# Shortening the start-up loads and the closing output stage of a hand-scheduled conditional-matmul and attention kernel

A Trainium2 kernel in raw Bass, reviewed for correctness before it was run.

## The reference

~~~python
import numpy as np
import jax
import jax.numpy as jnp
def _softmax(x, axis=-1):
    return jax.nn.softmax(x, axis=axis)
def _gelu(x):
    return jax.nn.gelu(x, approximate=True)
def _silu(x):
    return jax.nn.silu(x)
def _sigmoid(x):
    return jax.nn.sigmoid(x)
def _layernorm(x, axis=-1, eps=1e-05):
    m = jnp.mean(x, axis=axis, keepdims=True)
    v = jnp.var(x, axis=axis, keepdims=True)
    return (x - m) / jnp.sqrt(v + eps)
def _scatter_add(tgt, idx, src, axis=0):
    return tgt.at[idx].add(src)
def _segment_sum(src, seg, n):
    return jax.ops.segment_sum(src, seg, n)
kernel_name = 'mk_cond_resid_d2_seqx_r2_36115d'
def setup_inputs(seed: int=0):
    np.random.seed(seed)
    _w = jnp.asarray
    def _rec_inputs():
        import jax
        import jax.numpy as jnp
        _rk = jax.random.key(seed)
        x = -7.109e-05 + 0.9999 * jax.random.normal(jax.random.fold_in(_rk, 1), (32, 128, 1024), jnp.float32)
        _lenS = 128 - jax.random.randint(jax.random.fold_in(_rk, 7), (32,), 0, max(1, 128 // 4) + 1, jnp.int32)
        _lenS2 = 128 - jax.random.randint(jax.random.fold_in(_rk, 8), (32,), 0, max(1, 128 // 4) + 1, jnp.int32)
        itok_B_1_198 = jax.random.randint(jax.random.fold_in(_rk, 11), (32,), 1, 199, jnp.int32)
        cond_1 = jax.random.uniform(jax.random.fold_in(_rk, 12), (32, 1), jnp.float32, 0.0, 1.37214)
        return (x, itok_B_1_198, cond_1)
    x, itok_B_1_198, cond_1 = _rec_inputs()
    def _L0_cond_setup():
        import jax, jax.numpy as jnp
        import numpy as np
        B, C, T = (128, 128, 1024)
        S, D = (200, 128)
        key = jax.random.key(seed)
        k1, k2, k3 = jax.random.split(key, 3)
        x = jax.random.normal(k1, (B, C, T), dtype=jnp.float32)
        conditions = jax.random.randint(k2, (B,), 0, S, dtype=jnp.int64)
        weights = jax.random.normal(k3, (S, C, D), dtype=jnp.float32) / jnp.sqrt(jnp.float32(C))
        return {'x': x, 'conditions': conditions, 'weights': weights}
    _L0_cond_all = _L0_cond_setup()
    _L0_cond_in = {k: v for k, v in _L0_cond_all.items() if k in ('weights',)}
    del _L0_cond_all
    def _L1_cond_setup():
        import jax, jax.numpy as jnp
        import numpy as np
        B, S, D_MODEL, NHEAD = (4, 1024, 1024, 16)
        HEAD_DIM = D_MODEL // NHEAD
        key = jax.random.key(seed)
        ks = jax.random.split(key, 6)
        scale = 1.0 / np.sqrt(D_MODEL)
        return {'hidden_states': jax.random.normal(ks[0], (B, S, D_MODEL), dtype=jnp.float32), 'attention_precision': jax.random.uniform(ks[1], (B, 1, 1), dtype=jnp.float32, minval=0.5, maxval=2.0), 'Wq': jax.random.normal(ks[2], (D_MODEL, D_MODEL), dtype=jnp.float32) * scale, 'Wk': jax.random.normal(ks[3], (D_MODEL, D_MODEL), dtype=jnp.float32) * scale, 'Wv': jax.random.normal(ks[4], (D_MODEL, D_MODEL), dtype=jnp.float32) * scale, 'Wo': jax.random.normal(ks[5], (D_MODEL, D_MODEL), dtype=jnp.float32) * scale}
    _L1_cond_all = _L1_cond_setup()
    _L1_cond_in = {k: v for k, v in _L1_cond_all.items() if k in ('Wq', 'Wk', 'Wv', 'Wo')}
    del _L1_cond_all
    return {'x': x, 'itok_B_1_198': itok_B_1_198, 'cond_1': cond_1, 'L0_cond_weights': _L0_cond_in['weights'], 'L1_cond_Wq': _L1_cond_in['Wq'], 'L1_cond_Wk': _L1_cond_in['Wk'], 'L1_cond_Wv': _L1_cond_in['Wv'], 'L1_cond_Wo': _L1_cond_in['Wo']}
def reference(x, itok_B_1_198, cond_1, L0_cond_weights, L1_cond_Wq, L1_cond_Wk, L1_cond_Wv, L1_cond_Wo):
    import jax
    import jax.numpy as jnp
    def _L0_cond_ref(x, conditions, weights):
        import jax, jax.numpy as jnp
        import numpy as np
        B, C, T = (128, 128, 1024)
        S, D = (200, 128)
        w = weights[conditions]
        return jnp.einsum('bct,bcd->bdt', x, w)
    def _L1_cond_ref(hidden_states, attention_precision, Wq, Wk, Wv, Wo):
        import jax, jax.numpy as jnp
        import numpy as np
        B, S, D_MODEL, NHEAD = (4, 1024, 1024, 16)
        HEAD_DIM = D_MODEL // NHEAD
        b, s, _ = hidden_states.shape
        def proj(x, W):
            y = jnp.einsum('bsd,ed->bse', x, W)
            return y.reshape(b, s, NHEAD, HEAD_DIM).transpose(0, 2, 1, 3)
        q = proj(hidden_states, Wq)
        k = proj(hidden_states, Wk)
        v = proj(hidden_states, Wv)
        beta = jnp.minimum(attention_precision, 4.0)[:, None]
        q = q * beta
        scores = jnp.einsum('bhqd,bhkd->bhqk', q, k) / np.sqrt(HEAD_DIM)
        causal = jnp.tril(jnp.ones((s, s), dtype=bool))
        scores = jnp.where(causal, scores, jnp.finfo(scores.dtype).min)
        attn = jax.nn.softmax(scores, axis=-1)
        out = jnp.einsum('bhqk,bhkd->bhqd', attn, v)
        out = out.transpose(0, 2, 1, 3).reshape(b, s, D_MODEL)
        return jnp.einsum('bsd,ed->bse', out, Wo)
    x = x + _L0_cond_ref(x, itok_B_1_198, L0_cond_weights)
    x = x + _L1_cond_ref(x, cond_1[:, None, :], L1_cond_Wq, L1_cond_Wk, L1_cond_Wv, L1_cond_Wo)
    return x
_drawn_inputs = setup_inputs
def setup_inputs(seed=0):
    import zlib
    import numpy as np
    out = dict(_drawn_inputs(seed))
    spreads = {}
    factors = {}
    for name, (base, spread) in spreads.items():
        noise = np.random.default_rng([zlib.crc32(name.encode()), seed]).standard_normal(out[name].shape)
        drawn = base * np.exp(spread * noise) if base else spread * noise
        out[name] = jnp.asarray(drawn.astype(out[name].dtype))
    for name, factor in factors.items():
        out[name] = (out[name] * factor).astype(out[name].dtype)
    return out
~~~

## The kernel before

This version passed the check below.

Parts that the change does not touch are left out, as marked.

~~~python
from contextlib import ExitStack
import numpy as np
import concourse.bass as bass
from concourse import mybir
B, S, D, H, HD = 32, 128, 1024, 16, 64
GB = 4
NG = B // GB
T = GB * S
DC = D // 128
NC = 4
NW = 200
NEG = -3.0e38
NGRP = 2 * NG
STEPS = 64
PAIR = 28
NP = B // 2
T_SEV = 64
T_ATT = T_SEV + PAIR * (NP - 2)
T_END = T_ATT + NGRP * STEPS
N_OUT = GB * 2
T_PAIR = T_END + N_OUT * DC
NPAIR = (NG - 1) * GB // 2
T_OUT = T_PAIR + NPAIR * PAIR
TICK = 4
T_START = -14
X_BACK = 4 * 16
GROUP = (7, 0, 1, 2, 3, 4, 5, 6, 6, 7, 0, 1, 2, 3, 4, 5)
# ... lines 28 to 34 left out
def cond_attention(nc, x, idx, cond, w0, wq, wk, wv, wo, mask_d, ident_d, out):
    f32, f32r, i32 = mybir.dt.float32, mybir.dt.float32r, mybir.dt.int32
    ACT, ALU, AX = mybir.ActivationFunctionType, mybir.AluOpType, mybir.AxisListType.X
    pe, act, dve, pool, sp = nc.tensor, nc.scalar, nc.vector, nc.gpsimd, nc.sync
    x1_d = nc.dram_tensor("x1_scratch", [B, 128, D], f32).ap()
    xth_d = nc.dram_tensor("xth_scratch", [NG, 128, DC * T], f32).ap()
    xtl_d = nc.dram_tensor("xtl_scratch", [NG, 128, DC * T], f32).ap()
    v_d = nc.dram_tensor("v_scratch", [2, NG, 128, GB * 512], f32).ap()
    wh_d = nc.dram_tensor("wh_scratch", [2, 128, DC * 512], f32).ap()
    wl_d = nc.dram_tensor("wl_scratch", [2, 128, DC * 512], f32).ap()
    at_d = nc.dram_tensor("at_scratch", [NG, 128, DC * T], f32).ap()
    wo_d = nc.dram_tensor("wo_scratch", [8, 128, 4 * 512], f32).ap()
    woh_d = nc.dram_tensor("woh_scratch", [3, 128, 4 * 512], f32).ap()
    wol_d = nc.dram_tensor("wol_scratch", [3, 128, 4 * 512], f32).ap()
    with ExitStack() as ctx:
        def sb(name, shape, dt=f32, where=ctx):
            return where.enter_context(nc.sbuf_tensor("t_" + name, shape, dt))
        def pb(name):
            return ctx.enter_context(nc.psum_tensor("p_" + name, [128, 512], f32))
        def sem(name):
            return ctx.enter_context(nc.semaphore(name))
# ... lines 56 to 61 left out
        XH = [sb("XH0", [128, DC, T], f32r)]
        XL = [sb("XL0", [128, DC, T], f32r)]
        WSH, WSL = [None] * 7, [None] * 7
# ... lines 65 to 67 left out
        with ExitStack() as early:
            for n in range(3):
                slot(n, early)
            with nc.sbuf_tensor("t_W0a", [128, DC, 512], f32) as tile:
                W0 = [tile]
            slot(3, early)
        WH, WL, WX = [], [], []
        for n in range(2):
            WH.append(sb(f"WH{n}", [128, DC, 512], f32r))
            with nc.sbuf_tensor(f"t_WX{n}", [128, DC, 512], f32) as tile:
                WX.append(tile)
            WL.append(sb(f"WL{n}", [128, DC, 512], f32r))
        with ExitStack() as early:
            slot(4, early)
            with nc.sbuf_tensor("t_W0b", [128, DC, 512], f32) as tile:
# ... lines 83 to 88 left out
        with nc.sbuf_tensor("t_Y1", [128, DC, 256], f32) as tile:
            Y1 = tile
        with nc.sbuf_tensor("t_VV0", [128, GB, 8, 128], f32r) as tile:
            VV = [tile]
        VH = [sb("VH0", [128, GB, 512], f32r)]
        with nc.sbuf_tensor("t_R1", [128, 2, D], f32) as tile:
            R1 = tile
        VL = [sb("VL0", [128, GB, 512], f32r)]
        with ExitStack() as early:
            SH = sb("SH", [128, 4, 512], f32r, early)
            SL = sb("SL", [128, 4, 512], f32r, early)
        with ExitStack() as early:
            BH = sb("BH", [128, 4, 512], f32r, early)
            BL = sb("BL", [128, 4, 512], f32r, early)
        with nc.sbuf_tensor("t_VV1", [128, GB, 8, 128], f32r) as tile:
# ... lines 104 to 106 left out
        with ExitStack() as early:
            XR = sb("XR", [128, DC, 256], f32, early)
            with nc.sbuf_tensor("t_TS1", [128, 4, 512], f32) as tile:
                TS = [None, tile]
            GA = sb("GA", [128, 3, 512], f32, early)
            SUM = sb("SUM", [128, 3, 512], f32, early)
            VR = sb("VR", [128, 4, 512], f32, early)
            with nc.sbuf_tensor("t_TS0", [128, 4, 512], f32) as tile:
                TS[0] = tile
            XT = [sb("XT3", [128, D], f32, early)]
            PRH = sb("PRH", [128, 1024], f32r, early)
            XT = [sb(f"XT{n}", [128, D], f32, early) for n in range(3)] + XT
# ... lines 119 to 123 left out
        with nc.sbuf_tensor("t_VX", [128, GB, 512], f32) as tile:
            VX = tile
        WEH = sb("WEH", [128, 4, 512], f32r)
        with nc.sbuf_tensor("t_TB", [128, 4, 8, 32], f32) as tile:
            TB = tile
            with nc.sbuf_tensor("t_PT2", [128, GB, 256], f32) as tile:
                PT2 = tile
        WEL = sb("WEL", [128, 4, 512], f32r)
        PT = sb("PT", [128, GB, 256])
        xr = [sb(f"xr{n}", [128, D]) for n in range(2)]
        PP = sb("PP", [128, GB, 2, 128])
        with nc.sbuf_tensor("t_LATE", [128, 4, 512], f32) as tile:
            LATE = tile
        KH = sb("KH", [128, GB, 256], f32r)
        KL = sb("KL", [128, GB, 256], f32r)
        QH = sb("QH", [128, T], f32r)
        QL = sb("QL", [128, T], f32r)
        with nc.sbuf_tensor("t_PS", [128, 8, 2, 128], f32r) as tile:
            PS = tile
        PTH = sb("PTH", [128, GB, 256], f32r)
        PTL = sb("PTL", [128, GB, 256], f32r)
        AT = sb("AT", [128, 2, 2, 128])
        AC = sb("AC", [128, 2, 2, 128])
        with nc.sbuf_tensor("t_WR", [128, 2, 512], f32) as tile:
            WR = tile
        OH = sb("OH", [128, 512], f32r)
        OL = sb("OL", [128, 512], f32r)
        PJ = [pb(f"PJ{n}") for n in range(3)]
        SC = [pb("SC0"), pb("SC1")]
        PV2 = ctx.enter_context(nc.psum_tensor("p_PV", [128, 2, 512], f32))
        PV = [PV2[:, 0, :], PV2[:, 1, :]]
        LP = pb("LP")
# ... lines 156 to 241 left out
        TURNED = ((-64, -44, -33, (-19, -16.25), (-16.75, -14.5), (-14.75, -13), 9, 6.75), (-54, -34, -23, (-10, -8.75), (-8, -7), (-7, -5.5), 9, 6.75))
        FIRST_TURNED = {6: (-56, -36, -25, (-16, -13.5), (-14, -11.75), (-12, -10), 9, 6.75), 7: (-44, -26, -15, (-6.75, -5.5), (-5, -4), (-4, -2.5), 7, 6), 8: (-64, -44, -33, (-19, -16.25), (-16.75, -14.5), (-14.75, -13), 8, 5.75)}
# ... lines 244 to 261 left out
            l0_wi.put(t + q - 10.5, bb)
            l0_wh.put(t + q - wh_lead, bb)
            l0_wl.put(t + q - wh_lead + 0.75, bb)
            l0_back.put(t + back, bb)
            for h in range(2):
                l0_xh.put(t + q - xh_lead + 2.5 * h, (bb, h))
                l0_xl.put(t + q - xh_lead + 1 + 2.5 * h, (bb, h))
                l0_a.put(t + q + 3 * h, (bb, h))
                l0_x1.put(t + q + 3 * h + 0.75, (bb, h))
                l0_turn.put(t + turn[h], (bb, h))
                x_high.put(t + high[h], (bb, h))
                x_low.put(t + low[h], (bb, h))
        l0_wi.put(-8, 0)
        l0_wh.put(-6.5, 0)
        l0_wl.put(-6.75, 0)
        for h in range(2):
            l0_xh.put(-10 + h, (0, h))
            l0_xl.put(-9.5 + h, (0, h))
            l0_a.put(-5.5 + h, (0, h))
            l0_x1.put(-4 + h, (0, h))
            l0_b.put(-3 + h, (0, h))
            l0_X.put(-2 + 0.25 * h, (0, h))
            l0_XL.put(-1.5 + 0.25 * h, (0, h))
        for b in range(1, GB):
            plan_l0(b, 8 * b - 9)
# ... lines 287 to 334 left out
        for j in range(NGRP):
            t0 = T_ATT + STEPS * j
            for c in range(NC):
# ... lines 338 to 352 left out
                    sc_at.put(a + k, GB * n + u)
                    mask_at.put(a + 1 + 2 * k, GB * n + u)
                    exp_at.put(a + (2, 3, 4, 5)[u], GB * n + u)
                move_at.put(a + 10, n)
                for k in range(2):
                    P = 2 * n + k
                    recip_at.put(a + 4 + 2 * k, P)
                    norm_at.put(a + 4.25 + 2 * k, P)
                    turn_at.put(a + 7.5 + 1.5 * k, P)
                    last = n == 4 * NGRP - 1
                    half_at.put(a + (20 if last else 25.25) + 0.5 * k, P)
                    ptl_at.put(a + (20.75 if last else 26) + 1.5 * k, P)
                    v = a + (27.25 + 3.25 * k if last else 29 + 4.5 * k)
                    own = v + (1.75 if n >= 4 * NGRP - 2 else (1.75, 8.5)[k])
                    for z in range(2):
                        pv_at.put(v, 2 * P + z)
                    other_at.put(v + 0.75, P)
                    own_at.put(own, P)
                    at_at.put(own + (3.25 if P == 2 * (4 * NGRP - 1) - 1 else 1.25), P)
            if j and j != NG:
                for i in range(8):
                    X_load.put(t0 - STEPS + ((25.5, 41.5)[i // 4] if j in (1, NG + 1) else (9.5, 25.5, 41.5)[i // 3]), (j, i))
            for k in range(2):
                V_load.put(t0 + ((-11, 2.75)[k] if j == 0 else -38.5 + 16 * k if j == NG else -6.5), (j, k))
            for u in range(GB):
# ... lines 378 to 393 left out
        SUM_PLACE = (0, 1, 3, 2)
        RAW = (3, 4, 6, 5, 7)
        BY_DVE = (3, 4, 6, 7)
# ... lines 397 to 460 left out
        XHP, XLP = ([t[:].rearrange("p d t -> p (d t)").rearrange("p (b d t) -> p b d t", b=2, d=DC) for t in ts] for ts in (XH, XL))
# ... lines 462 to 482 left out
        T_PLACE = (0, 1, 3, 2)
        T_SLOT = (4, 3, 1, 5)
# ... lines 485 to 514 left out
        S_ORDER = (1, 2, 0, 3)
# ... lines 516 to 539 left out
        OPERAND = (0, 4, 1, 5, 3, 2, 6)
# ... lines 541 to 722 left out
        def pe_values(U):
            n, u, z = U // GB, U % GB, U % 2
            j, c = divmod(n, NC)
            P = U // 2
# ... lines 727 to 732 left out
            for h in range(2):
                moving = PS[:, 2 * u + h].rearrange("p a q -> p (a q)")
                mm = pe.matmul(PV2[:, z, 256 * h:256 * h + 256], VV[j % 2][:, u, 2 * c + h, :], moving, start=True, stop=True)
            mm.then_inc(pe_pv, 1)
        def pe_l0_a(bb, h):
            bank = l0_bank(bb, h)
            if bb < GB:
                if bb == 0 and h == 0:
# ... lines 741 to 745 left out
                    pe.wait_ge(l0_wl_done, 1)
                    pe.matmul(bank[:], wl[:], xh[0][:], start=False, stop=True).then_inc(pe_a, 1)
                    return
                pe.wait_ge(l0_wl_done, bb + 1)
# ... lines 750 to 752 left out
            else:
# ... lines 754 to 758 left out
                else:
                    pe.wait_ge(dve_X, l0_bank_before(bb, h))
                    if bb > GB and h == 1:
                        pe.wait_ge(dve_XR, raw_done(dve, bb - 1, 1))
            three(bank[:], wh[:], wl[:], xh[h][:], xl[h][:], True, True).then_inc(pe_a, 1)
        def pe_l0_b(bb, h):
            bank = l0_bank(bb, h)
# ... lines 766 to 768 left out
            for k in range(4):
                mm = pe.transpose(bank[:, k * 128:(k + 1) * 128], x1_half_of(bb, h)[:, k * 128:(k + 1) * 128], ident[:])
            mm.then_inc(pe_b, 1)
        def pe_out_step(tick):
            if tick < T_END * TICK or tick >= T_PAIR * TICK or tick % TICK:
# ... lines 774 to 801 left out
            if last:
                mm.then_inc(pe_o, 1)
        def pe_product(q, i):
            bank = p_bank(q, i)
# ... lines 806 to 808 left out
            if i in (2, 3, 5, 6):
                if i == 2:
                    pe.wait_ge(act_f, q + 1)
                else:
                    pe.wait_ge(dve_c, 6 * q + {3: 1, 5: 3, 6: 4}[i])
            elif q >= 2:
                pe.wait_ge(dve_c, 6 * (q - 2) + 6)
            elif q == 1:
                pe.wait_ge(dve_out, N_OUT)
            else:
                pe.wait_ge(dve_out, GB)
            if q == 0 and i in (1, 3, 4, 5):
                if i == 3:
                    pe.wait_ge(pool_O, 4)
                else:
                    pe.wait_ge(dve_O, wo_done({1: 6, 4: 4, 5: 7}[i], 3))
            for d in range(4):
                mm = three(bank[:], lh[:, d], ll[:, d], rh[:, d], rl[:, d], i in (0, 1, 4) and d == 0, d == 3, i in (2, 3, 5, 6))
            mm.then_inc(pe_R, 1)
        def pe_zeros(n):
            pe.wait_ge(pool_z, 1)
            for _ in range(n):
                pe.matmul(PJ[2][:], PRH[:, 0:128], PRH[:, 0:512], start=True, stop=True)
        def pe_program():
            pe_zeros(11)
            for tick in range(T_START * TICK, (T_OUT + 4) * TICK):
                for kind, item, d in step_at(tick):
                    pe_step(kind, item, d)
                for p, i, d in P_at(tick):
                    pe_v_step(p, i, d)
                pe_out_step(tick)
                for q, i in R_at(tick):
                    pe_product(q, i)
                for bb, h in l0_a(tick):
                    pe_l0_a(bb, h)
                    if bb == 0 and h == 1:
                        pe_zeros(1)
# ... lines 846 to 858 left out
        def act_X_half(bb, h):
# ... lines 860 to 866 left out
            if p >= 2 and h == 0 and b == 0:
                act.wait_ge(s_xt[p % 2], 32 * (p // 2))
            act.activation(x_place(XHP, bb, slice(h * 4, h * 4 + 4)), four(l0_bank(bb, h)[:]), ACT.Copy).then_inc(act_X, 1)
            if p < 2 or h:
                return
# ... lines 872 to 878 left out
        def act_x_high(bb, h):
# ... lines 880 to 886 left out
            if h == 0 and b == 0:
                act.wait_ge(s_xt[p % 2], 32 * (p // 2))
            act.activation(x_place(XHP, bb, slice(h * 4, h * 4 + 4)), raw_x(p, b, h), ACT.Copy).then_inc(act_X, 1)
        def act_sum_high(p, i):
            k, s = p - 2, S_ORDER[i]
# ... lines 892 to 897 left out
        def act_v_out(n):
# ... lines 899 to 905 left out
            if n >= 4:
                act.wait_ge(s_V[n % 4], 16 * (n // 4))
            act.activation(v_slot(n), bank[:], ACT.Copy).then_inc(act_v, 1)
        def act_load_wo(k):
            act.wait_ge(pe_k, 62 if k == 4 else 64)
            act.dma_start(wo_half(k, 1).rearrange("p d e -> p (d e)"), wo_d[k]).then_inc(l_O[k], 16)
        def act_wo_high(k, d):
            if d == 0:
                act.wait_ge(l_O[k], 16)
                if k == 3:
                    act.wait_ge(pool_vl, GB * NGRP)
                else:
                    act.wait_ge(pe_k, 62 if k == 4 else 64)
            act.activation(wo_tile(k)[0][:, d], wo_half(k, 1)[:, d], ACT.Copy).then_inc(act_O, 1)
        def act_program():
            for tick in range(T_START * TICK, (T_OUT + 4) * TICK):
                for bb in l0_wh(tick):
                    act.wait_ge(l0_wi_done, bb + 1)
                    if bb:
                        act.wait_ge(pe_a, 2 * bb)
                    act.activation(wh[:], wr[bb % 4][:], ACT.Copy).then_inc(act_wh, 1)
                for bb, h in l0_xh(tick):
                    act_x_halves(bb, h)
                for bb, h in l0_x1(tick):
                    act.wait_ge(pe_a, 2 * bb + h + 1)
                    if h == 0 and not turned_by_dve(bb):
                        if bb < GB:
                            act.wait_ge(dve_xl, 2 * bb + 2)
# ... lines 934 to 959 left out
                for wi in w_high(tick):
                    act.wait_ge(l_wv[wv_load(wi)], 16 if wi < DC else 32)
                    act.activation(wv_tile(wi)[0], W0[wi // 8][:, wi % 8, :], ACT.Copy).then_inc(act_w, 1)
                for c, i in T_high(tick):
                    act.wait_ge(dve_T, 4 * c + i + 1)
                    act.wait_ge(dve_w, 16)
                    act.activation(WSH[T_SLOT[i]][:, c, :], raw_wv(c)[T_PLACE[i]], ACT.Copy).then_inc(act_T, 1)
                for m in p_split(tick):
                    raw, high, low = qk_piece(m)
# ... lines 969 to 1060 left out
        def dve_X_half(bb, h):
# ... lines 1062 to 1067 left out
            else:
                dve.wait_ge(act_X, 2 * bb + h + 1)
            dve.tensor_tensor(x_place(XLP, bb, chunks), bank, x_place(XHP, bb, chunks).bitcast(f32), ALU.subtract).then_inc(dve_X, 1)
            if p < 2 or h == 0:
                return
            if p > 2 and b == 0:
                dve.wait_ge(pool_Z, 4 * (k - 1) + 4)
            elif p > 2:
                dve.wait_ge(pool_Z, 4 * (k - 1) + 1)
            dve.tensor_copy(raw_x(p, b, 1), bank).then_inc(dve_XR, 1)
        def dve_gather(p, i):
            k = p - 2
            dve.wait_ge(pe_P, 7 * k + (2, 4, 5, 6, 7)[i])
            bank = v_bank(p, (1, 3, 4, 5, 6)[i])[:]
            if i == 0:
                dve.wait_ge(act_r, k + 1)
                if k:
                    dve.wait_ge(dve_g, 5 * k)
                dve.tensor_tensor(GA[:, 1, :], bank, GA[:, 0, :], ALU.add).then_inc(dve_g, 1)
            elif i == 1:
                dve.tensor_tensor(GA[:, 2, :], bank, GA[:, 0, :], ALU.add).then_inc(dve_g, 1)
            else:
                n = 2 * GB + 4 * k + i - 1
                if i == 2:
                    dve.wait_ge(dve_g, 5 * k + 2)
                dve.wait_ge(s_V[n % 4], 16 * (n // 4))
                dve.tensor_tensor(v_slot(n), bank, GA[:, (2, 0, 1)[i - 2], :], ALU.add).then_inc(dve_g, 1)
        def dve_program():
            dve.wait_ge(l_ix, 16)
            dve.tensor_scalar(ix2[:], ix[:], 0, NW, ALU.is_lt, ALU.mult).then_inc(dve_ix, 1)
            dve.wait_ge(dve_ix, 1)
            dve.tensor_tensor(ix[:], ix[:], ix2[:], ALU.add).then_inc(dve_ix, 1)
            dve.wait_ge(dve_ix, 2)
            dve.tensor_scalar(ix2[:], ix[:], 0, NW - 1, ALU.max, ALU.min).then_inc(dve_ix, 1)
            for tick in range(T_START * TICK, (T_OUT + 4) * TICK):
                if tick == 60 * TICK:
# ... lines 1104 to 1110 left out
                if 0 in l0_wi(tick):
                    dve.wait_ge(l_w0[0], 16)
                    dve.wait_ge(l_ident, 16)
                    dve.tensor_tensor(wr[0][:], wr[0][:], ident[:], ALU.add).then_inc(l0_wi_done, 1)
                if 0 in l0_wl(tick):
                    dve.wait_ge(act_wh, 1)
# ... lines 1117 to 1134 left out
                    dve.wait_ge(act_S, 4 * (p - 2) + i + 1)
                    dve.tensor_tensor(four(SL[:, s, :]), x_sum(s), four(SH[:, s, :]).bitcast(f32), ALU.subtract).then_inc(dve_S, 1)
                for wi in w_low(tick):
                    high, low = wv_tile(wi)
                    dve.wait_ge(act_w, wi + 1)
                    dve.tensor_tensor(low, W0[wi // 8][:, wi % 8, :], high.bitcast(f32), ALU.subtract).then_inc(dve_w, 1)
                for c, i in T_add(tick):
                    left, right = ((1, 0), (3, 1), (3, 0), (2, 3))[i]
                    raw = raw_wv(c)
                    if i:
                        dve.wait_ge(dve_T, 4 * c + i)
                    else:
                        dve.wait_ge(l_T[c % 2], 64 * (c // 2 + 1))
                    dve.tensor_tensor(raw[T_PLACE[i]], raw[left], raw[right], ALU.subtract).then_inc(dve_T, 1)
                for c, i in T_low(tick):
                    dve.wait_ge(act_T, 4 * c + i + 1)
                    high, low = WSH[T_SLOT[i]][:, c, :], WSL[T_SLOT[i]][:, c, :]
                    dve.tensor_tensor(low, raw_wv(c)[T_PLACE[i]], high.bitcast(f32), ALU.subtract).then_inc(dve_TL, 1)
                for m in p_split(tick - TICK):
                    raw, high, low = qk_piece(m)
                    dve.wait_ge(act_p, m + 1)
                    dve.tensor_tensor(low, raw, high.bitcast(f32), ALU.subtract).then_inc(dve_p, 1)
                for n in kl_ev(tick):
                    pj = PJ[bank_of["k", n]][:].rearrange("p (b s) -> p b s", b=GB)
                    for h in range(2):
# ... lines 1160 to 1165 left out
                for U in mask_at(tick):
# ... lines 1167 to 1174 left out
                    dve.scalar_tensor_tensor(
                        out=PP[:, u], in0=SC[u // 2][:, 256 * (u % 2):256 * (u % 2) + 256].rearrange("p (h k) -> p h k", h=2), scalar=beta[:, bb:bb + 1],
                        in1=mask[:].unsqueeze(1).to_broadcast([128, 2, 128]), op0=ALU.mult, op1=ALU.add).then_inc(dve_s, 1)
                for U in mask_at(tick):
                    u = U % GB
                    dve.wait_ge(dve_s, U + 1)
                    dve.tensor_reduce(st[:, 0, u, :], PP[:, u], AX, ALU.max, negate=True).then_inc(dve_m, 1)
                for P in recip_at(tick):
                    u = 2 * (P % 2)
# ... lines 1184 to 1187 left out
                for P in own_at(tick):
# ... lines 1189 to 1194 left out
                    for h in range(2):
                        r = slice(64 * h, 64 * h + 64)
                        both = PV2[r, :, 256 * h:256 * h + 256].rearrange("p u (a q) -> p u q a", a=2)
                        dve.tensor_reduce(at_tile(P)[r], both, AX, ALU.add).then_inc(dve_M, 1)
                for c, k in O_split(tick - TICK):
                    dve.wait_ge(act_O, 3 * c + k + 1)
# ... lines 1201 to 1210 left out
                for q, i in c_at(tick):
                    dve.wait_ge(pe_R, 7 * q + i + 2)
                    bank = p_bank(q, i + 1)[:]
                    if i == 0:
# ... lines 1215 to 1217 left out
                        else:
                            dve.wait_ge(s_at[1], 16 * 64)
                        dve.tensor_tensor(LATE[:, 1, :], bank, LATE[:, 0, :], ALU.add).then_inc(dve_c, 1)
                    elif i == 2:
                        if q == 0:
                            dve.wait_ge(s_out[2], 32)
                        dve.tensor_tensor(LATE[:, 2, :], bank, LATE[:, 0, :], ALU.add).then_inc(dve_c, 1)
                    else:
                        b, half = {1: (0, 0), 3: (1, 1), 4: (1, 0), 5: (0, 1)}[i]
                        if i == 1:
                            dve.wait_ge(l_xp[q % 2], xp_loaded(q))
                        else:
                            dve.wait_ge(pool_x, 3 * q + {3: 3, 4: 1, 5: 2}[i])
                        dve.tensor_tensor(x1_half(q, b, half), bank, x1_half(q, b, half), ALU.add).then_inc(dve_c, 1)
                for o in o_evict(tick):
                    dve.wait_ge(pe_o, o + 1)
                    dve.wait_ge(l_x1[o % 4], 16 * (o // 4 + 1))
                    dve.tensor_tensor(out_tile(o), plain_bank(o)[:], out_tile(o), ALU.add).then_inc(dve_out, 1)
        def pool_x_sum(p, i):
            k = p - 2
            a11, a12, a21, a22 = raw_x(p, 0, 0), raw_x(p, 0, 1), raw_x(p, 1, 0), raw_x(p, 1, 1)
            if i == 0:
                wait_moved(pool, 2 * p + 1, 1)
                if k:
                    pool.wait_ge(dve_S, 4 * (k - 1) + 3)
                pool.tensor_tensor(x_sum(0), a21, a22, ALU.add).then_inc(pool_Z, 1)
            elif i == 1:
                pool.wait_ge(pool_Z, 4 * k + 1)
# ... lines 1246 to 1257 left out
        def pool_program():
            pool.memset(PRH[:].bitcast(f32), 0.0).then_inc(pool_z, 1)
            for tick in range(T_START * TICK, (T_OUT + 4) * TICK):
# ... lines 1261 to 1275 left out
                for bb in l0_wi(tick):
# ... lines 1277 to 1279 left out
                    if bb == 1:
                        pool.wait_ge(l_ident, 16)
                        pool.wait_ge(l0_wi_done, 1)
                    pool.tensor_tensor(wr[bb % 4][:], wr[bb % 4][:], ident[:], ALU.add).then_inc(l0_wi_done, 1)
                for bb in l0_wl(tick):
                    if bb == 0:
# ... lines 1286 to 1307 left out
                for P in at_at(tick):
                    pool.wait_ge(dve_M, 2 * P + 2)
                    pool.tensor_tensor(at_tile(P), at_tile(P), AC[:, P % 2], ALU.add).then_inc(pool_at, 1)
                for y in y_low(tick):
                    cols = slice(y * 128, (y + 1) * 128)
                    pool.wait_ge(act_Y, y + 1)
                    pool.tensor_tensor(XL[1][:, :, cols], y_piece(y), XH[1][:, :, cols].bitcast(f32), ALU.subtract).then_inc(pool_Y, 1)
                for c, k in O_add(tick):
                    left, right = ((1, 0), (3, 1), (3, 0), (2, 3))[k]
# ... lines 1317 to 1327 left out
                for q, i in S_add(tick):
                    (a11, a21), (a12, a22) = ([y_half(q, k)[:, :, b, :] for b in range(2)] for k in range(2))
                    if i == 0:
# ... lines 1331 to 1333 left out
                        else:
                            pool.wait_ge(s_O, 16 * 40)
                            pool.wait_ge(l_P, 160 * 64)
                        pool.tensor_tensor(sums(0), a21, a22, ALU.add).then_inc(pool_S, 1)
                    elif i == 1:
                        pool.wait_ge(pool_S, 4 * q + 1)
# ... lines 1340 to 1347 left out
                for q, i in x_at(tick):
# ... lines 1349 to 1352 left out
                    else:
                        pool.wait_ge(dve_c, 6 * q + (1, 3)[i - 1])
                    pool.tensor_tensor(x1_half(q, b, half), x1_half(q, b, half), LATE[:, i, :], ALU.add).then_inc(pool_x, 1)
        def sp_load_x(bb):
            old = x_prior(bb)
# ... lines 1358 to 1366 left out
        def sp_load_blocks(bb):
            sp.wait_ge(s_x1[x_slot(bb)], 16 * x_uses(bb))
            for j in range(4):
                src = x1_d[bb][:, 256 * j:256 * j + 256].rearrange("(i c) e -> c i e", c=32)
                to = x_tile(bb)[32 * j:32 * j + 32].rearrange("c (i e) -> c i e", i=4)
                sp.dma_start(to, src).then_inc(l_x[x_slot(bb)], 16)
        def sp_load_w0(bb):
            z = bb % 4
            if bb == 0:
                sp.wait_ge(dve_ix, 3)
            if bb >= 4:
                sp.wait_ge(l0_wl_done, bb - 3)
            r = sp.value_load(ix2[0:1, bb:bb + 1], min_val=0, max_val=NW - 1)
            sp.dma_start(wr[z][:], w0[bass.ds(r, 1), :, :].rearrange("o c d -> (o c) d")).then_inc(l_w0[z], 16)
        def sp_load_wv(wi):
            half, d = divmod(wi, DC)
            sp.dma_start(W0[half][:, d, :], wv[d * 128:(d + 1) * 128, half * 512:(half + 1) * 512]).then_inc(l_wv[wv_load(wi)], 16)
        def sp_load_sums(c):
            if c >= 2:
                sp.wait_ge(dve_TL, 4 * (c - 1))
            for place in range(4):
                r0, c0 = 512 * (place // 2) + 128 * c, 512 * (place % 2)
                sp.dma_start(raw_wv(c)[place], wv[r0:r0 + 128, c0:c0 + 512]).then_inc(l_T[c % 2], 16)
        def sp_store_X(p, low):
            g, b = divmod(p, 2)
            if low:
                sp.wait_ge(dve_X, 4 * p + 4)
            else:
                sp.wait_ge(act_X, 4 * p + 4)
            src = (XHP, XLP)[low][0][:, b].bitcast(f32).rearrange("p d t -> p (d t)")
            sp.dma_start((xth_d, xtl_d)[low][g][:, 2048 * b:2048 * b + 2048], src).then_inc(s_xt[b], 16)
        def sp_store_v(n):
            bb, half = v_piece(n)
            g, b = divmod(bb, GB)
            k, i = divmod(n - 2 * GB, 4)
# ... lines 1402 to 1405 left out
            else:
                sp.wait_ge(dve_g, 5 * k + i + 2)
            sp.dma_start(v_d[half][g][:, b * 512:(b + 1) * 512], v_slot(n)).then_inc(s_V[n % 4], 16)
        def sp_load_qk(m):
            which, k = divmod(m - 16, 8)
# ... lines 1411 to 1416 left out
        def sp_store_qk(m):
# ... lines 1418 to 1420 left out
            sp.wait_ge(act_p, m + 1)
            sp.dma_start(wh_d[which][:, cols], high.bitcast(f32)).then_inc(s_p, 16)
            sp.wait_ge(dve_p, m + 1)
            sp.dma_start(wl_d[which][:, cols], low.bitcast(f32)).then_inc(s_p, 16)
        def qk_half(n, low, cells):
            return (wh_d, wl_d)[low][n - 2][:, 1024 * cells.start:1024 * cells.stop]
        def sp_load_W(n, part):
            cells = (slice(0, 1), slice(1, 2), slice(2, 4))[part]
            if n < 2:
                if part == 0:
                    sp.wait_ge(pe_P, 7 * (NP - 3) + 2 * n + 2)
                cols = slice(1024 * cells.start, 1024 * cells.stop)
                sp.dma_start(WX[n][:].rearrange("p d e -> p (d e)")[:, cols], (wq, wk)[n][0][:, cols]).then_inc(l_W[n][part], 16)
                return
            for low in range(2):
                if low == 0:
                    sp.wait_ge((pe_q, pe_k)[n - 2], 4 * NG - (3, 2, 0)[part])
                to = w_columns((WH, WL)[low][n % 2])[:, cells].bitcast(f32).rearrange("p c d e -> p (c d e)")
                sp.dma_start(to, qk_half(n, low, cells)).then_inc(l_W[n][part], 16)
        def sp_load_W1(n):
            if n == 0:
                sp.wait_ge(s_p, 32 * 16)
                sp.wait_ge(pe_k, 4 * (NG - 1))
            for low in range(2):
                to = first_columns((XH, XL)[low], n).bitcast(f32).rearrange("p d e -> p (d e)")
                sp.dma_start(to, qk_half(2 + n, low, slice(0, 1))).then_inc(l_W1, 16)
        def sp_load_X(j, i):
            z, g = x_at_(j), GROUP[j]
# ... lines 1449 to 1457 left out
            to = (XH, XL)[low][z][:].bitcast(f32).rearrange("p d t -> p (d t)")[:, cols]
            sp.dma_start(to, (xth_d, xtl_d)[low][g][:, cols]).then_inc((l_XH, l_XL)[low][z], 16)
        def sp_load_V(j, k):
            if j == 0:
# ... lines 1462 to 1466 left out
            cols = slice(1024 * k, 1024 * k + 1024)
            sp.dma_start(VX[:, 2 * k:2 * k + 2, :].rearrange("p u e -> p (u e)"), v_d[j // NG][GROUP[j]][:, cols]).then_inc(l_V[k], 16)
        def sp_load_x1(o):
            b, half = turns[o]
# ... lines 1471 to 1494 left out
        def sp_load_y(y):
# ... lines 1496 to 1501 left out
            sp.dma_start(y_piece(y), src).then_inc(l_y, 16)
        def sp_load_wo_rows(c, place):
            if place == 0:
                if c == 0:
# ... lines 1506 to 1508 left out
            r0, c0 = 512 * (place // 2) + 128 * c, 512 * (place % 2)
            sp.dma_start(wo_rows(place), wo[r0:r0 + 128, c0:c0 + 512]).then_inc(l_rows[place], 16)
        def sp_store_wo(c, k):
            cols = slice(c * 512, (c + 1) * 512)
            sp.wait_ge(act_O, 3 * c + k + 1)
            sp.dma_start(woh_d[k][:, cols], OH[:].bitcast(f32)).then_inc(s_O, 16)
            sp.wait_ge(dve_O, 3 * c + k + 1)
            sp.dma_start(wol_d[k][:, cols], OL[:].bitcast(f32)).then_inc(s_O, 16)
        def sp_store_wo_sum(c, k):
            sp.wait_ge(pool_T, 4 * c + k + 1)
# ... lines 1519 to 1535 left out
        def sp_load_pair(q):
# ... lines 1537 to 1546 left out
            for k in range(2):
                to = y_half(q, k).rearrange("p d b s -> p d (b s)")
                sp.dma_start(to, src[:, 4 * k:4 * k + 4, b * 128:b * 128 + 256]).then_inc(l_yp[q % 2], 16)
        def sp_load_pair_x1(q):
            if q == 0:
# ... lines 1552 to 1555 left out
            else:
                sp.wait_ge(s_op[q % 2], 64 * (q // 2))
            for k, bb in enumerate(batches(q)):
                tile = R1[:, k, :] if q % 2 else xr[k][:]
                if turned_by_dve(bb):
                    sp.dma_start(tile, x1_d[bb]).then_inc(l_xp[q % 2], 16)
                else:
                    for j in range(4):
                        src = x1_d[bb].rearrange("p (t j r) -> p j t r", t=DC, j=4)[:, j]
                        sp.dma_start(tile[:, 256 * j:256 * j + 256].rearrange("p (t r) -> p t r", t=DC), src).then_inc(l_xp[q % 2], 16)
        def sp_program():
            sp.dma_start(ix[:], idx).then_inc(l_ix, 16)
            sp_load_x(0)
            sp.dma_start(ident[:], ident_d).then_inc(l_ident, 16)
            sp_load_w0(0)
            for wi in range(4):
                sp_load_wv(wi)
            sp_load_x(1)
            sp_load_w0(1)
            for wi in range(4, 8):
                sp_load_wv(wi)
            sp_load_wv(8)
            sp_load_x(2)
            sp_load_wv(9)
            sp_load_w0(2)
            sp_load_wv(10)
            sp_load_wv(11)
            sp_load_x(3)
            sp_load_w0(3)
            for wi in range(12, 16):
                sp_load_wv(wi)
            for tick in range(T_START * TICK, (T_OUT + 4) * TICK):
# ... lines 1588 to 1630 left out
                    sp_load_wo_rows(c, place)
                for c, k in O_split(tick - TICK):
                    sp_store_wo(c, k)
                for c, k in O_add(tick - 6 * TICK):
                    sp_store_wo_sum(c, k)
                for k in O_copy(tick):
                    sp_copy_wo(k)
                for k in O_fetch(tick):
                    if k < 4:
                        sp_load_wo(k)
                for q, i in o_store(tick):
                    b, half = {1: (0, 0), 3: (1, 1), 4: (1, 0), 5: (0, 1)}[i]
                    sp.wait_ge(dve_c, 6 * q + i + 1)
                    sp.dma_start(out[batches(q)[b]][:, half * 512:(half + 1) * 512], x1_half(q, b, half)).then_inc(s_op[q % 2], 16)
                for q in yp_load(tick):
                    sp_load_pair(q)
                for q in xp_load(tick):
                    sp_load_pair_x1(q)
                for o in x1_load(tick):
                    sp_load_x1(o)
                for o in o_evict(tick):
                    b, half = turns[o]
                    sp.wait_ge(dve_out, o + 1)
                    sp.dma_start(out[GROUP[NG] * GB + b][:, half * 512:(half + 1) * 512], out_tile(o)).then_inc(s_out[o % 4], 16)
            for n in range(4):
                sp.wait_ge(s_out[n], 16 * 2)
            sp.wait_ge(s_op[0], 64 * 7)
            sp.wait_ge(s_op[1], 64 * 7)
            sp_wait_at(NGRP)
        sp_program()
        pool_program()
        dve_program()
        act_program()
        pe_program()
_OUT = ((B, S, D), "float32")
def kernel(x, itok_B_1_198, cond_1, L0_cond_weights, L1_cond_Wq, L1_cond_Wk, L1_cond_Wv, L1_cond_Wo):
    import concourse.bacc as bacc
    from concourse.bass_utils import run_bass_kernel_spmd
    f = np.float32
    rows = np.arange(128)
# ... lines 1671 to 1687 left out
    args = [nc.dram_tensor(n, a.shape, mybir.dt.from_np(a.dtype), kind="ExternalInput").ap() for n, a in arrays.items()]
    out = nc.dram_tensor("out", _OUT[0], mybir.dt.from_np(np.dtype(_OUT[1])), kind="ExternalOutput").ap()
# ... lines 1690 to 1693 left out
~~~

## The change

The change trims both ends of the schedule. At the start, four `wv` chunks are issued from the ScalarE queue instead of SP, the first weight add moves earlier, one more warm-up matmul runs, and the `wv` quadrant loads become two full-row DMAs per step. At the end, the last pair's final product finishes in two column halves, so that adding and storing the first 256 columns overlaps the matmuls of the second 256. Semaphore totals are adjusted to match, and the first value product of the last attention step moves 0.75 step earlier.

~~~diff
--- before.py
+++ after.py
@@ -270,9 +270,9 @@
                 l0_x1.put(t + q + 3 * h + 0.75, (bb, h))
                 l0_turn.put(t + turn[h], (bb, h))
                 x_high.put(t + high[h], (bb, h))
                 x_low.put(t + low[h], (bb, h))
-        l0_wi.put(-8, 0)
+        l0_wi.put(-8.75, 0)
         l0_wh.put(-6.5, 0)
         l0_wl.put(-6.75, 0)
         for h in range(2):
             l0_xh.put(-10 + h, (0, h))
@@ -361,9 +361,9 @@
                     turn_at.put(a + 7.5 + 1.5 * k, P)
                     last = n == 4 * NGRP - 1
                     half_at.put(a + (20 if last else 25.25) + 0.5 * k, P)
                     ptl_at.put(a + (20.75 if last else 26) + 1.5 * k, P)
-                    v = a + (27.25 + 3.25 * k if last else 29 + 4.5 * k)
+                    v = a + (26.5 + 4 * k if last else 29 + 4.5 * k)
                     own = v + (1.75 if n >= 4 * NGRP - 2 else (1.75, 8.5)[k])
                     for z in range(2):
                         pv_at.put(v, 2 * P + z)
                     other_at.put(v + 0.75, P)
@@ -821,17 +821,22 @@
                 if i == 3:
                     pe.wait_ge(pool_O, 4)
                 else:
                     pe.wait_ge(dve_O, wo_done({1: 6, 4: 4, 5: 7}[i], 3))
-            for d in range(4):
+            final = q == NPAIR - 1 and i == 6
+            for d in range(3 if final else 4):
                 mm = three(bank[:], lh[:, d], ll[:, d], rh[:, d], rl[:, d], i in (0, 1, 4) and d == 0, d == 3, i in (2, 3, 5, 6))
-            mm.then_inc(pe_R, 1)
+            if not final:
+                mm.then_inc(pe_R, 1)
+                return
+            for cols in (slice(0, 256), slice(256, 512)):
+                three(bank[:, cols], lh[:, 3], ll[:, 3], rh[:, 3, cols], rl[:, 3, cols], False, True, True).then_inc(pe_R, 1)
         def pe_zeros(n):
             pe.wait_ge(pool_z, 1)
             for _ in range(n):
                 pe.matmul(PJ[2][:], PRH[:, 0:128], PRH[:, 0:512], start=True, stop=True)
         def pe_program():
-            pe_zeros(11)
+            pe_zeros(12)
             for tick in range(T_START * TICK, (T_OUT + 4) * TICK):
                 for kind, item, d in step_at(tick):
                     pe_step(kind, item, d)
                 for p, i, d in P_at(tick):
@@ -917,8 +922,11 @@
                 else:
                     act.wait_ge(pe_k, 62 if k == 4 else 64)
             act.activation(wo_tile(k)[0][:, d], wo_half(k, 1)[:, d], ACT.Copy).then_inc(act_O, 1)
         def act_program():
+            act.wait_ge(dve_ix, 3)
+            for d in range(4):
+                act.dma_start(W0[0][:, d, :], wv[d * 128:(d + 1) * 128, 0:512]).then_inc(l_wv[wv_load(d)], 16)
             for tick in range(T_START * TICK, (T_OUT + 4) * TICK):
                 for bb in l0_wh(tick):
                     act.wait_ge(l0_wi_done, bb + 1)
                     if bb:
@@ -1143,9 +1151,9 @@
                     raw = raw_wv(c)
                     if i:
                         dve.wait_ge(dve_T, 4 * c + i)
                     else:
-                        dve.wait_ge(l_T[c % 2], 64 * (c // 2 + 1))
+                        dve.wait_ge(l_T[c % 2], 32 * (c // 2 + 1))
                     dve.tensor_tensor(raw[T_PLACE[i]], raw[left], raw[right], ALU.subtract).then_inc(dve_T, 1)
                 for c, i in T_low(tick):
                     dve.wait_ge(act_T, 4 * c + i + 1)
                     high, low = WSH[T_SLOT[i]][:, c, :], WSL[T_SLOT[i]][:, c, :]
@@ -1227,9 +1235,15 @@
                         if i == 1:
                             dve.wait_ge(l_xp[q % 2], xp_loaded(q))
                         else:
                             dve.wait_ge(pool_x, 3 * q + {3: 3, 4: 1, 5: 2}[i])
-                        dve.tensor_tensor(x1_half(q, b, half), bank, x1_half(q, b, half), ALU.add).then_inc(dve_c, 1)
+                        if q < NPAIR - 1 or i < 5:
+                            dve.tensor_tensor(x1_half(q, b, half), bank, x1_half(q, b, half), ALU.add).then_inc(dve_c, 1)
+                        else:
+                            for k in range(2):
+                                cols = slice(256 * k, 256 * k + 256)
+                                dve.wait_ge(pe_R, 7 * q + 7 + k)
+                                dve.tensor_tensor(x1_half(q, b, half)[:, cols], bank[:, cols], x1_half(q, b, half)[:, cols], ALU.add).then_inc(dve_c, 1)
                 for o in o_evict(tick):
                     dve.wait_ge(pe_o, o + 1)
                     dve.wait_ge(l_x1[o % 4], 16 * (o // 4 + 1))
                     dve.tensor_tensor(out_tile(o), plain_bank(o)[:], out_tile(o), ALU.add).then_inc(dve_out, 1)
@@ -1383,11 +1397,11 @@
             sp.dma_start(W0[half][:, d, :], wv[d * 128:(d + 1) * 128, half * 512:(half + 1) * 512]).then_inc(l_wv[wv_load(wi)], 16)
         def sp_load_sums(c):
             if c >= 2:
                 sp.wait_ge(dve_TL, 4 * (c - 1))
-            for place in range(4):
-                r0, c0 = 512 * (place // 2) + 128 * c, 512 * (place % 2)
-                sp.dma_start(raw_wv(c)[place], wv[r0:r0 + 128, c0:c0 + 512]).then_inc(l_T[c % 2], 16)
+            for k in range(2):
+                r0 = 512 * k + 128 * c
+                sp.dma_start(TS[c % 2][:, 2 * k:2 * k + 2, :].rearrange("p n m -> p (n m)"), wv[r0:r0 + 128, :]).then_inc(l_T[c % 2], 16)
         def sp_store_X(p, low):
             g, b = divmod(p, 2)
             if low:
                 sp.wait_ge(dve_X, 4 * p + 4)
@@ -1567,10 +1581,8 @@
             sp.dma_start(ix[:], idx).then_inc(l_ix, 16)
             sp_load_x(0)
             sp.dma_start(ident[:], ident_d).then_inc(l_ident, 16)
             sp_load_w0(0)
-            for wi in range(4):
-                sp_load_wv(wi)
             sp_load_x(1)
             sp_load_w0(1)
             for wi in range(4, 8):
                 sp_load_wv(wi)
@@ -1639,10 +1651,14 @@
                     if k < 4:
                         sp_load_wo(k)
                 for q, i in o_store(tick):
                     b, half = {1: (0, 0), 3: (1, 1), 4: (1, 0), 5: (0, 1)}[i]
-                    sp.wait_ge(dve_c, 6 * q + i + 1)
-                    sp.dma_start(out[batches(q)[b]][:, half * 512:(half + 1) * 512], x1_half(q, b, half)).then_inc(s_op[q % 2], 16)
+                    parts = 2 if q == NPAIR - 1 and i == 5 else 1
+                    for k in range(parts):
+                        n = 512 // parts
+                        sp.wait_ge(dve_c, 6 * q + i + 1 + k)
+                        to = out[batches(q)[b]][:, half * 512 + n * k:half * 512 + n * k + n]
+                        sp.dma_start(to, x1_half(q, b, half)[:, n * k:n * k + n]).then_inc(s_op[q % 2], 16)
                 for q in yp_load(tick):
                     sp_load_pair(q)
                 for q in xp_load(tick):
                     sp_load_pair_x1(q)
@@ -1654,9 +1670,9 @@
                     sp.dma_start(out[GROUP[NG] * GB + b][:, half * 512:(half + 1) * 512], out_tile(o)).then_inc(s_out[o % 4], 16)
             for n in range(4):
                 sp.wait_ge(s_out[n], 16 * 2)
             sp.wait_ge(s_op[0], 64 * 7)
-            sp.wait_ge(s_op[1], 64 * 7)
+            sp.wait_ge(s_op[1], 64 * 7 + 16)
             sp_wait_at(NGRP)
         sp_program()
         pool_program()
         dve_program()
~~~

## The check

The check is the build for the chip, then a run in the instruction-level simulator with its race detector on. The run must end, and the outputs must be finite and agree with the reference within bounds. The ways it can end:

A. it passes
B. a data race: two accesses to the same memory (SBUF, PSUM or DRAM) that nothing orders, a PSUM bank conflict among them
C. a semaphore race: a wait that different increments can meet, or an increment or clear that is not ordered with a wait and can change what the wait sees
D. deadlock or hang: instructions wait on each other for ever, whether the build finds the cycle, the simulator stops, or the run times out
E. NaN or inf turns up in an output or on the way
F. wrong values: finite, but they differ from the reference by more than the check allows
G. a read of memory that was never written or still holds another tile's data, or an access out of bounds
H. the build refuses the kernel: no space, an operand or instruction that the hardware rules do not allow, or a check of the builder such as low-precision accumulation
I. the chip stops the program with an error

## The review, before the run

**Final product, PE against DVE (least trusted).** `NPAIR` is 14, so `final` is q = 13, i = 6.
- Chunks d = 0..2 accumulate over the full bank. Chunk 3 then runs as two calls, on `bank[:, 0:256]` and `bank[:, 256:512]`, each ending in `.then_inc(pe_R, 1)`.
- Before this product `pe_R` is 7·13 + 6 = 97. The first half makes it 98 and the second 99.
- DVE at i = 5 waits for 7q + i + 2 = 98, then in the loop for `7 * q + 7 + k`, which is 98 and 99. The counts are right, and each half's bytes are complete when read.
- At 98 DVE starts reading `bank[:, 0:256]` while PE goes straight on to write `bank[:, 256:512]`. Nothing orders that read against the second `three(...)`.
- `p_bank` gives one 512-column fp32 bank of 2 KiB, and both accesses cover all 128 partitions, so every quadrant is shared.
- The Trainium skill's PSUM page says that a TensorE write and a VectorE read in one bank and quadrant collide even at disjoint columns, and that software must guard by bank.
- Every full evacuation visible in the old code signals only after a product's last matmul in the bank, for example `mm.then_inc(pe_R, 1)` after d = 3 and `pe_pv` after h = 1. This is the first visible place that signals half-way through a bank. No shown line closes it.

**`dve_c` and the stores.** The last i = 5 adds two, giving 84 and 85. SP waits `6 * q + i + 1 + k`, also 84 and 85. No later pair waits on these counts. `s_op[1]` receives 7·64 + 16, which equals the new final wait. `sp_load_pair_x1` needs at most 64·6. Column ranges of `out` and `x1_half` agree. Safe.

**Accumulation flags.** The split calls pass start False and last argument True, the values that i = 6 had before. No half clears written-bits. Values should be unchanged.

**`wv` chunks on ScalarE.** ACT waits `dve_ix` ≥ 3, which depends only on the index load and DVE's first three instructions, so no cycle forms. SP drops the same four loads, so `l_wv` totals hold. The doubt is `wv_load`, which is not shown. If chunks 8..11 shared semaphores with 0..3, a wait for 16 could now be met from either queue. The form `16 if wi < DC else 32` reads more like one semaphore per early chunk and one per pair of late chunks. That would be safe.

**Quadrant loads.** `r0 = 512 * k + 128 * c` over all 1024 columns fills places 2k and 2k+1 with columns 0..511 and 512..1023. This is the old mapping, provided `raw_wv(c)[place]` is `TS[c % 2][:, place, :]`. Each c now gives 2·16 = 32, and DVE waits `32 * (c // 2 + 1)`. Reuse at c ≥ 2 still waits `dve_TL` ≥ 4(c − 1), so the slot is free.

**Schedule moves.**
- `l0_wi` at −8.75 now precedes the second `l0_xl` at −8.5 on DVE. It needs only SP loads.
- The last step's k = 0 product moves from a + 27.25 to a + 26.5. That is still after `ptl_at` at a + 20.75 and after the previous P's `own_at` at about a + 19.25.
- Its `other_at` and `own_at` move with it, so no dependency points backwards in ticks.

**Warm-up.** The twelfth zero matmul writes `PJ[2]` from initialised `PRH`, in PE order before real use. Safe.

**Shapes and hardware rules.** `rh[:, 3, cols]` is [128, 256] f32r, the output is [128, 256] within one bank, and the row DMA is 128 × 1024 fp32 on both sides. No new uninitialised read is visible.

The arithmetic closes everywhere except the half-bank overlap, and byte-level ordering does not remove a bank-level conflict.

Chances: A 31%, B 56%, C 6%, D 1%, E 1%, F 1%, G 1%, H 2%, I 1%.

Forecast: B

## The result

The version failed with a data race.

~~~text
PsumBankConflict: PSUM bank conflict (core 0): DVE READ(p_PJ2) and the earlier PE WRITE(p_PJ2) both use PSUM bank 2, partitions 0-31, and nothing orders them: the earlier instruction is PE instruction #7348 and engine DVE is only synchronized with PE instructions through #7345. Two engines may not access one 2048-byte PSUM bank within the same 32-partition quadrant at the same time, reads included and whether or not their bytes overlap (here partitions 0-127 on PE and 0-127 on DVE): the bank is one single-ported RAM per partition and the hardware does not arbitrate. On trn2 the NEFF runs to completion and NRT reports TRAINIUM_NC_ERROR_TYPE_PSUM_COLLISION (NRT_EXEC_COMPLETED_WITH_ERR, code 1004), a colliding read can return corrupted data and a colliding Activation or DVE write is mostly dropped; measured for every pairing of a PE write, an Activation read or write and a DVE read or write in one block, clean across quadrants and across banks. Order the two with a semaphore wait, or put them on different banks. (neuron-cc's scheduler fences such pairs, in a pass concourse does not run; Tile serializes the accesses to each PSUM bank.)
Prior Instruction I-20606 :  PE Matmult out=[dt.float32@p_PJ2_set+256:[[512, 128], [1, 256]]] in=[dt.float32r@t_WEH_set+1792:[[2048, 128], [1, 256]], dt.float32r@t_XL1_set+3456:[[4096, 128], [1, 128]]] start_tensor_calc=False stop_tensor_calc=True tile_size=(128, 128) tile_position=(0, 0)  update:S[product]++1
Current Instruction I-8262 : DVE TensorTensor wait:S[product]>=98 out=[dt.float32@t_R1_set+512:[[2048, 128], [1, 256]]] in=[dt.float32@p_PJ2_set:[[512, 128], [1, 256]], dt.float32@t_R1_set+512:[[2048, 128], [1, 256]]] op=AluOpType.add  update:S[gathered]++1
~~~

## The repair

A later version passed the same check. Against the failing version:

~~~diff
--- before.py
+++ after.py
@@ -816,26 +816,21 @@
             elif q == 1:
                 pe.wait_ge(dve_out, N_OUT)
             else:
                 pe.wait_ge(dve_out, GB)
             if q == 0 and i in (1, 3, 4, 5):
                 if i == 3:
                     pe.wait_ge(pool_O, 4)
                 else:
                     pe.wait_ge(dve_O, wo_done({1: 6, 4: 4, 5: 7}[i], 3))
-            final = q == NPAIR - 1 and i == 6
-            for d in range(3 if final else 4):
+            for d in range(4):
                 mm = three(bank[:], lh[:, d], ll[:, d], rh[:, d], rl[:, d], i in (0, 1, 4) and d == 0, d == 3, i in (2, 3, 5, 6))
-            if not final:
-                mm.then_inc(pe_R, 1)
-                return
-            for cols in (slice(0, 256), slice(256, 512)):
-                three(bank[:, cols], lh[:, 3], ll[:, 3], rh[:, 3, cols], rl[:, 3, cols], False, True, True).then_inc(pe_R, 1)
+            mm.then_inc(pe_R, 1)
         def pe_zeros(n):
             pe.wait_ge(pool_z, 1)
             for _ in range(n):
                 pe.matmul(PJ[2][:], PRH[:, 0:128], PRH[:, 0:512], start=True, stop=True)
         def pe_program():
             pe_zeros(12)
             for tick in range(T_START * TICK, (T_OUT + 4) * TICK):
                 for kind, item, d in step_at(tick):
                     pe_step(kind, item, d)
@@ -1230,25 +1225,19 @@
                         if q == 0:
                             dve.wait_ge(s_out[2], 32)
                         dve.tensor_tensor(LATE[:, 2, :], bank, LATE[:, 0, :], ALU.add).then_inc(dve_c, 1)
                     else:
                         b, half = {1: (0, 0), 3: (1, 1), 4: (1, 0), 5: (0, 1)}[i]
                         if i == 1:
                             dve.wait_ge(l_xp[q % 2], xp_loaded(q))
                         else:
                             dve.wait_ge(pool_x, 3 * q + {3: 3, 4: 1, 5: 2}[i])
-                        if q < NPAIR - 1 or i < 5:
-                            dve.tensor_tensor(x1_half(q, b, half), bank, x1_half(q, b, half), ALU.add).then_inc(dve_c, 1)
-                        else:
-                            for k in range(2):
-                                cols = slice(256 * k, 256 * k + 256)
-                                dve.wait_ge(pe_R, 7 * q + 7 + k)
-                                dve.tensor_tensor(x1_half(q, b, half)[:, cols], bank[:, cols], x1_half(q, b, half)[:, cols], ALU.add).then_inc(dve_c, 1)
+                        dve.tensor_tensor(x1_half(q, b, half), bank, x1_half(q, b, half), ALU.add).then_inc(dve_c, 1)
                 for o in o_evict(tick):
                     dve.wait_ge(pe_o, o + 1)
                     dve.wait_ge(l_x1[o % 4], 16 * (o // 4 + 1))
                     dve.tensor_tensor(out_tile(o), plain_bank(o)[:], out_tile(o), ALU.add).then_inc(dve_out, 1)
         def pool_x_sum(p, i):
             k = p - 2
             a11, a12, a21, a22 = raw_x(p, 0, 0), raw_x(p, 0, 1), raw_x(p, 1, 0), raw_x(p, 1, 1)
             if i == 0:
                 wait_moved(pool, 2 * p + 1, 1)
@@ -1646,38 +1635,34 @@
                 for c, k in O_add(tick - 6 * TICK):
                     sp_store_wo_sum(c, k)
                 for k in O_copy(tick):
                     sp_copy_wo(k)
                 for k in O_fetch(tick):
                     if k < 4:
                         sp_load_wo(k)
                 for q, i in o_store(tick):
                     b, half = {1: (0, 0), 3: (1, 1), 4: (1, 0), 5: (0, 1)}[i]
-                    parts = 2 if q == NPAIR - 1 and i == 5 else 1
-                    for k in range(parts):
-                        n = 512 // parts
-                        sp.wait_ge(dve_c, 6 * q + i + 1 + k)
-                        to = out[batches(q)[b]][:, half * 512 + n * k:half * 512 + n * k + n]
-                        sp.dma_start(to, x1_half(q, b, half)[:, n * k:n * k + n]).then_inc(s_op[q % 2], 16)
+                    sp.wait_ge(dve_c, 6 * q + i + 1)
+                    sp.dma_start(out[batches(q)[b]][:, half * 512:(half + 1) * 512], x1_half(q, b, half)).then_inc(s_op[q % 2], 16)
                 for q in yp_load(tick):
                     sp_load_pair(q)
                 for q in xp_load(tick):
                     sp_load_pair_x1(q)
                 for o in x1_load(tick):
                     sp_load_x1(o)
                 for o in o_evict(tick):
                     b, half = turns[o]
                     sp.wait_ge(dve_out, o + 1)
                     sp.dma_start(out[GROUP[NG] * GB + b][:, half * 512:(half + 1) * 512], out_tile(o)).then_inc(s_out[o % 4], 16)
             for n in range(4):
                 sp.wait_ge(s_out[n], 16 * 2)
             sp.wait_ge(s_op[0], 64 * 7)
-            sp.wait_ge(s_op[1], 64 * 7 + 16)
+            sp.wait_ge(s_op[1], 64 * 7)
             sp_wait_at(NGRP)
         sp_program()
         pool_program()
         dve_program()
         act_program()
         pe_program()
 _OUT = ((B, S, D), "float32")
 def kernel(x, itok_B_1_198, cond_1, L0_cond_weights, L1_cond_Wq, L1_cond_Wk, L1_cond_Wv, L1_cond_Wo):
     import concourse.bacc as bacc
~~~

## Which parts matter

Each of these was run through the same check:

- only the part of the repair at lines 825 to 832 (from `final = q == NPAIR - 1 and i == 6`) of the failing version: deadlocked ("DeadlockException: Deadlock detected! / simulate(): machine quiescent with 2 timeline(s) still parked — deadlock: /   core 0 I-2801: parked on SemWait { wait: SyncWait { sync_type: semaphore, id: 254, ant_name: Some("gathered"), wait_mode: sem_ge_imm, wait_value: Some(85), wait_reg: None }, receive_overhead_ns: 0 }")
- the repair without its part at lines 1239 to 1245 (from `if q < NPAIR - 1 or i < 5:`) of the failing version: deadlocked ("DeadlockException: Deadlock detected! / simulate(): machine quiescent with 1 timeline(s) still parked — deadlock: /   core 0 I-8262: parked on SemWait { wait: SyncWait { sync_type: semaphore, id: 252, ant_name: Some("product"), wait_mode: sem_ge_imm, wait_value: Some(99), wait_reg: None }, receive_overhead_ns: 7 }")
- the repair without its part at lines 1655 to 1660 (from `parts = 2 if q == NPAIR - 1 and i == 5 else 1`) of the failing version: deadlocked ("DeadlockException: Deadlock detected! / simulate(): machine quiescent with 1 timeline(s) still parked — deadlock: /   core 0 I-2801: parked on SemWait { wait: SyncWait { sync_type: semaphore, id: 254, ant_name: Some("gathered"), wait_mode: sem_ge_imm, wait_value: Some(85), wait_reg: None }, receive_overhead_ns: 0 }")
- the repair without its part at lines 1674 to 1674 (from `sp.wait_ge(s_op[1], 64 * 7 + 16)`) of the failing version: deadlocked ("DeadlockException: Deadlock detected! / simulate(): machine quiescent with 1 timeline(s) still parked — deadlock: /   core 0 I-2806: parked on SemWait { wait: SyncWait { sync_type: semaphore, id: 248, ant_name: Some("store_pair1"), wait_mode: sem_ge_imm, wait_value: Some(464), wait_reg: None }, receive_overhead_ns: 0 }")
- only the part of the repair at lines 1239 to 1245 (from `if q < NPAIR - 1 or i < 5:`) of the failing version: failed with a data race, as before
- only the part of the repair at lines 1655 to 1660 (from `parts = 2 if q == NPAIR - 1 and i == 5 else 1`) of the failing version: failed with a data race, as before

## Why

**The fault.** The last product is split into two column halves of one PSUM bank, and each half signals separately:

`for cols in (slice(0, 256), slice(256, 512)):`
`three(bank[:, cols], lh[:, 3], ll[:, 3], rh[:, 3, cols], rl[:, 3, cols], False, True, True).then_inc(pe_R, 1)`

The DVE consumer starts on the first signal with `dve.wait_ge(pe_R, 7 * q + 7 + k)`. PE has no wait between the two halves, so it may be writing columns 256..511 while DVE reads columns 0..255.

**How the message comes about.**
- `final` holds for q = 13, i = 6. The 13 earlier products of seven parts and parts 0..5 of this one give 91 + 6 = 97.
- The first half raises `pe_R` to 98 and the second to 99.
- DVE at i = 5 waits for 7·13 + 5 + 2 = 98, and its k = 0 trip waits for 91 + 7 + 0 = 98. The tool's current instruction waits `S[product]>=98`. It writes `t_R1_set+512` over 256 columns, which is `x1_half` for b = 0, half = 1, columns 0..255.
- The prior instruction writes `p_PJ2_set+256` over 256 columns and carries `update:S[product]++1`, so it is the signalling matmul of the second half.
- DVE is ordered only "through #7345", and the conflicting write is #7348. The gap of three fits `three` issuing three matmuls, though its definition is left out.
- The bytes are disjoint, and the message says that does not matter: both accesses use bank 2 on partitions 0-127.

**What removes it.** The PE part (lines 825 to 832) restores four full-width chunks and one `mm.then_inc(pe_R, 1)` after the last of them. Value 98 then means that the whole bank is finished. Applied alone, this part ended in a deadlock instead of a race: SP was parked on `gathered` ≥ 85, with a second timeline parked that is not printed.

The DVE part alone and the store part alone each still failed with a data race.

**What the other parts do.** They bring the counts back into line. Leaving one out of the full repair gives these results:
- Without the DVE part, DVE waits for `product` ≥ 99, which a single signal never reaches.
- Without the store part, SP waits for `gathered` ≥ 85, while the restored single add stops at 84.
- Without line 1674, SP waits for `store_pair1` ≥ 464, while 448 arrive.

These three parts are therefore needed for this repair to pass, but by the code it is the PE part that takes away the unordered access. The repair without the PE part was not run. The repair is a cure, because DVE now reads after the bank's last write. It gives up the overlap between the two halves.

**What has nothing to do with it.** The passing version keeps the ScalarE loads of `wv`, the two-DMA `sp_load_sums`, `pe_zeros(12)`, `l0_wi.put(-8.75, 0)` and the moved value product.

A smaller alternative would keep the split and have both DVE trips wait for 7q + 8 = 99 (not run). Two halves in two different banks could keep the overlap, but i = 6 passes start False and so adds to what earlier parts left in the bank, so those parts would have to be split in the same way (not run).

**Not settled.** The evidence does not show how long the two accesses would overlap in time, or how much time the overlap would have saved.

## On a chip

It can do harm on a chip. The Trainium skill's PSUM page reports a TensorE write against a VectorE read in one bank and quadrant, disjoint columns included, ending in status 1004, with the reader mostly getting wrong data; here that data would be added into `R1` and stored to `out`. No chip run of this kernel is shown, so whether these two instructions would meet in time is not established.

## The review in hindsight

The review was right in both cause and letter. The deciding step was to follow PE past the first signal: "At 98 DVE starts reading `bank[:, 0:256]` while PE goes straight on to write `bank[:, 256:512]`." It had already found the counts and byte ranges correct, and still asked the separate question of what orders two engines on one bank. Its numbers 98 and 99 are those in the tool's messages.

The comparison with the old code, where the visible evacuations were signalled only after a product's last matmul in the bank, was a sound supporting sign. The chance of 31% left for a pass was generous, since the review had found no line that could order the pair. Its open doubt about `wv_load` turned out harmless: the passing version keeps those ScalarE loads.

## What to carry to other kernels

When a PSUM evacuation is split so that one engine reads part of a bank early, check what the producer does next in the same bank and quadrant; disjoint columns and correct counts do not order the two. Check that the signal the reader waits for covers the last matmul into that bank before the read, directly or through another engine's wait, or that the parts lie in different banks or quadrants, and that the next write into the same bank and quadrant waits for the reader. When such a split is undone, change every count that depended on it together: the runs that restored the PE part deadlocked whenever a consumer still expected the extra increment.
